# A change to a kernel

A Trainium2 kernel in Tile for eight cores. Each change is traced through the code before it is run; then its result is given, and at the end why.

## The inputs

From the reference program:

~~~python
kernel_name = 'mk_metaformer_d1_conv_nhwc384_1a5eb8'
_drawn_inputs = setup_float32
def setup_float32(seed: int = 0):
    np.random.seed(seed)
    _w = jnp.asarray
    def _rec_inputs():
        import jax
        import jax.numpy as jnp
        _gk = jax.random.key(0)
        x = -0.0005963 + 1.001 * jax.random.normal(jax.random.fold_in(_gk, 1), (8, 32, 32, 384), jnp.float32)
        return x
    x = _rec_inputs()
    def _L0_conv_setup():
        import jax, jax.numpy as jnp
        import numpy as np
        B, H, W, DIM = (8, 32, 32, 384)
        HEAD_DIM = 32
        NUM_HEADS = DIM // HEAD_DIM
        ATTN_DIM = NUM_HEADS * HEAD_DIM
        GP_NUM = 20
        key = jax.random.key(0)
        k1, k2, k3, k4 = jax.random.split(key, 4)
        x = jax.random.normal(k1, (B, H, W, DIM), dtype=jnp.float32)
        W_qkv = jax.random.normal(k2, (DIM, 3 * ATTN_DIM), dtype=jnp.float32) * DIM ** (-0.5)
        gp_w = jax.random.normal(k3, (GP_NUM, DIM), dtype=jnp.float32) * DIM ** (-0.5)
        t_param = jnp.ones((1,), dtype=jnp.float32)
        W_proj = jax.random.normal(k4, (ATTN_DIM, DIM), dtype=jnp.float32) * ATTN_DIM ** (-0.5)
        return {'x': x, 'W_qkv': W_qkv, 'gp_w': gp_w, 't_param': t_param, 'W_proj': W_proj}
    _L0_conv_all = _L0_conv_setup()
    _L0_conv_in = {k: v for k, v in _L0_conv_all.items() if k in ('W_qkv', 'gp_w', 't_param', 'W_proj', )}
    del _L0_conv_all
    def _L0_ffn_setup():
        import jax, jax.numpy as jnp
        import numpy as np
        D_MODEL = 384
        D_FF = 1536
        key = jax.random.key(0)
        k_x, k1, k2, k3, k4 = jax.random.split(key, 5)
        std = 0.02
        return {'x': jax.random.normal(k_x, (16, 2048, D_MODEL), dtype=jnp.float32), 'c_fc_1': std * jax.random.normal(k1, (1536, 32), dtype=jnp.float32), 'c_fc_2': std * jax.random.normal(k2, (1, 12), dtype=jnp.float32), 'c_proj_1': std * jax.random.normal(k3, (32, 1536), dtype=jnp.float32), 'c_proj_2': std * jax.random.normal(k4, (12, 1), dtype=jnp.float32)}
    _L0_ffn_all = _L0_ffn_setup()
    _L0_ffn_in = {k: v for k, v in _L0_ffn_all.items() if k in ('c_fc_1', 'c_fc_2', 'c_proj_1', 'c_proj_2', )}
    del _L0_ffn_all
    return {
        "x": x,
        "L0_conv_W_qkv": _L0_conv_in["W_qkv"],
        "L0_conv_gp_w": _L0_conv_in["gp_w"],
        "L0_conv_t_param": _L0_conv_in["t_param"],
        "L0_conv_W_proj": _L0_conv_in["W_proj"],
        "L0_ffn_c_fc_1": _L0_ffn_in["c_fc_1"],
        "L0_ffn_c_fc_2": _L0_ffn_in["c_fc_2"],
        "L0_ffn_c_proj_1": _L0_ffn_in["c_proj_1"],
        "L0_ffn_c_proj_2": _L0_ffn_in["c_proj_2"],
    }
def setup_float32(seed=0):
    import zlib
    import numpy as np
    out = dict(_drawn_inputs(seed))
    spreads = {}
    factors = {'L0_conv_gp_w': 8.0,
     'L0_ffn_c_fc_1': 8.0,
     'L0_ffn_c_fc_2': 8.0,
     'L0_ffn_c_proj_1': 8.0,
     'L0_ffn_c_proj_2': 8.0}
    for name, (base, spread) in spreads.items():
        noise = np.random.default_rng([zlib.crc32(name.encode()), seed]).standard_normal(out[name].shape)
        drawn = base * np.exp(spread * noise) if base else spread * noise
        out[name] = jnp.asarray(drawn.astype(out[name].dtype))
    for name, factor in factors.items():
        out[name] = (out[name] * factor).astype(out[name].dtype)
    return out
def setup_inputs():
    return {k: jnp.asarray(v).astype(jnp.bfloat16) for k, v in setup_float32(0).items()}
~~~

## The kernel

This version passes the check below. Lines that stand in the diff are not repeated here, as marked.

~~~python
from concourse import mybir
from concourse.masks import make_identity
from concourse.replica_groups import get_cc_xor_peer_info
BF = mybir.dt.bfloat16
F32 = mybir.dt.float32
AF = mybir.ActivationFunctionType
ALU = mybir.AluOpType
AX = mybir.AxisListType
NH = 12
# ... lines 10 to 72 stand in the diff
        nc.vector.reciprocal(rt[:], tf[:, 2:3])
        mv = sb.tile([128, NT, 2], F32, name="mv")
        rstd = sb.tile([128, NT], F32, name="rstd")
# ... lines 76 to 313 stand in the diff
                rank = arm.logical % 8
                if rank == 0:
# ... lines 316 to 329 stand in the diff
                    peer = get_cc_xor_peer_info(arm.logical, rank, node_id_4=arm.node_id_4)
                    for c in range(4):
                        ts = slice(2 * c, 2 * c + 2)
                        cc.remote_dma(outg[:, rank, ts, :], osb[:, ts, :], remote_sem=cc.sems[c], pid=peer.peer_pid,
                                      routing_id=peer.peer_routing_id, dma_engine_mask=peer.peer_dma_mask)
~~~

## The check

Each version is built for the chip and then run in the instruction-level simulator with its race detector on. The run must end, and the outputs must be finite and agree with the reference within bounds. A version can fail by a data race, a semaphore race, a deadlock, NaN or inf, wrong values, a read of memory that it has not written, or a refusal by the build. The simulator fills memory that was never written with NaN and refuses most reads of bytes that still belong to an earlier tile. Tile gives a tile its slot at its first write; tiles of one tag take their slots in the order in which the code first writes them, while other ready work may be reordered; a deadlock over slots is found when the kernel is built. The race detector takes semaphore waits and drains, with what follows from them, as order. Queue order serves between TensorE's matmuls and transposes, except in the row-tile case below; on another engine it does not order a compute instruction's write after an earlier compute instruction's read, whatever the distance. It also counts as data races, when nothing orders them, two engines on one PSUM bank and 32-partition quadrant, reads included; two matmuls from different row tiles of one tiling mode into one bank and quadrant; and two Pool instructions in which different Q7 cores both read or both write the same 16 partitions, the cores being counted from each operand's start partition. A wait on an engine's compute instruction covers its earlier compute instructions. Most reads of SBUF or PSUM bytes last written under another tensor's name are refused, padding included.

## Change 1, to the kernel above

~~~diff
--- before.py
+++ after.py
@@ -10,63 +10,62 @@
 NT = 8
 GP = 20
 SCALE = 32.0 ** -0.5
-LEAD = 4
+LEAD0 = 12
+LEAD = 14
+EARLY = 10
 def input_shard_spec():
     return {"x": (("core_a", "core_b", "hbm"), None, None, None)}
 def kernel(tc, ins, outs):
     nc = tc.nc
     x = ins["x"]
     out = outs[0]
-    sb = tc.sbuf_pool(name="sb", bufs=1)
-    ps = tc.psum_pool(name="ps", bufs=2)
-    with sb as sb, ps as ps, tc.sbuf_pool(name="wk", bufs=2) as wk:
-        def psm(dt=F32, name="m"):
-            return ps.tile([128, 512 if dt == F32 else 1024], dt, name=name, tag="m", bufs=2)
-        def pss(name="s"):
-            return ps.tile([128, 512], F32, name=name, tag="s", bufs=2)
-        def psg(dt=F32, name="g"):
-            return ps.tile([128, 1024 if dt == F32 else 2048], dt, name=name, tag="g", bufs=2)
-        xsb = sb.tile([128, NT, 384], BF, name="xsb")
+    with tc.sbuf_pool(name="sb", bufs=1) as sb, tc.psum_pool(name="ps", bufs=2) as ps, \
+            tc.sbuf_pool(name="wk", bufs=2) as wk:
+        def pst(tag, dt=F32):
+            n = 1024 if tag == "g" else 512
+            return ps.tile([128, n if dt == F32 else 2 * n], dt, name="ps_" + tag, tag=tag,
+                           bufs=2 if tag in "sg" else 1)
+        xsb = sb.tile([128, NT, 416], BF, name="xsb")
         xv = x[0].rearrange("h w c -> (h w) c").rearrange("(t p) c -> p t c", p=128)
+        tp = sb.tile([128, 1], BF, name="tp")
+        wx = sb.tile([128, 3, 1184], BF, name="wx")
+        gpin = sb.tile([GP, NH, 32], BF, name="gpin")
+        wpx = sb.tile([128, NH, 416], BF, name="wpx")
+        f1 = sb.tile([128, 12, 32], BF, name="f1")
+        p1 = sb.tile([32, 1536], BF, name="p1")
+        c2 = sb.tile([32, 12], BF, name="c2")
+        c2p = sb.tile([128, 12], BF, name="c2p")
         for t2 in range(4):
             eng = nc.sync if t2 % 2 == 0 else nc.scalar
-            eng.dma_start(out=xsb[:, 2 * t2:2 * t2 + 2, :], in_=xv[:, 2 * t2:2 * t2 + 2, :])
-        wx = sb.tile([128, 3, 1184], BF, name="wx")
+            eng.dma_start(out=xsb[:, 2 * t2:2 * t2 + 2, 0:384], in_=xv[:, 2 * t2:2 * t2 + 2, :])
+        nc.scalar.dma_start(out=tp[:], in_=ins["L0_conv_t_param"][:].unsqueeze(0).broadcast_to([128, 1]))
         nc.sync.dma_start(out=wx[:, :, 0:1152], in_=ins["L0_conv_W_qkv"].rearrange("(k p) c -> p k c", p=128))
-        gpin = sb.tile([GP, NH, 32], BF, name="gpin")
         nc.scalar.dma_start(out=gpin[:], in_=ins["L0_conv_gp_w"][:, :].flatten().rearrange("(h g d) -> g h d", h=NH, g=GP))
-        tp = sb.tile([128, 1], BF, name="tp")
-        nc.scalar.dma_start(out=tp[:], in_=ins["L0_conv_t_param"][:].unsqueeze(0).broadcast_to([128, 1]))
-        wpx = sb.tile([128, NH, 416], BF, name="wpx")
+        nc.sync.dma_start(out=c2[:], in_=ins["L0_ffn_c_fc_2"][:, :].broadcast_to([32, 12]))
+        nc.sync.dma_start(out=c2p[:], in_=ins["L0_ffn_c_proj_2"].rearrange("e o -> o e").broadcast_to([128, 12]))
         for q in range(4):
             nc.sync.dma_start(out=wpx[32 * q:32 * q + 32, :, 0:384],
                               in_=ins["L0_conv_W_proj"].rearrange("(h d) c -> d h c", d=32))
-        f1 = sb.tile([128, 12, 32], BF, name="f1")
         nc.sync.dma_start(out=f1[:], in_=ins["L0_ffn_c_fc_1"].rearrange("(i p) j -> p i j", p=128))
-        p1 = sb.tile([32, 1536], BF, name="p1")
         nc.sync.dma_start(out=p1[:], in_=ins["L0_ffn_c_proj_1"][:, :])
-        c2 = sb.tile([32, 12], BF, name="c2")
-        nc.sync.dma_start(out=c2[:], in_=ins["L0_ffn_c_fc_2"][:, :].broadcast_to([32, 12]))
-        c2p = sb.tile([32, 12], BF, name="c2p")
-        nc.sync.dma_start(out=c2p[:], in_=ins["L0_ffn_c_proj_2"].rearrange("e o -> o e").broadcast_to([32, 12]))
         ident = sb.tile([128, 128], BF, name="ident")
         make_identity(nc, ident[:])
+        mhalf = sb.tile([128, 4], F32, name="mhalf")
+        nc.gpsimd.memset(mhalf[:], -0.5)
         ones = sb.tile([128, 1], BF, name="ones")
-        nc.gpsimd.memset(ones[:], 1.0)
-        epst = sb.tile([128, 2], F32, name="epst")
-        nc.gpsimd.memset(epst[:, 0:1], 1e-6)
-        nc.gpsimd.memset(epst[:, 1:2], 1e-5)
+        nc.vector.memset(ones[:], 1.0)
         bd = sb.tile([128, 3, 4, GP], BF, name="bd")
-        nc.gpsimd.memset(bd[:], 0.0)
+        nc.vector.memset(bd[:], 0.0)
         gwt = sb.tile([128, NT, NH, 32], BF, name="gwt")
-        nc.gpsimd.memset(gwt[:], 0.0)
+        nc.gpsimd.memset(gwt[:, :, :, GP:32], 0.0)
         gwzt = sb.tile([128, 2, NT, 32], BF, name="gwzt")
-        nc.gpsimd.memset(gwzt[:], 0.0)
+        nc.gpsimd.memset(gwzt[:, :, :, GP:32], 0.0)
         tf = sb.tile([128, 4], F32, name="tf")
         nc.vector.tensor_scalar(tf[:, 0:1], tp[:], -1.0, None, ALU.mult)
         nc.vector.tensor_tensor(tf[:, 1:2], tp[:], tf[:, 0:1], ALU.min)
         nc.scalar.activation(tf[:, 1:2], tf[:, 1:2], AF.Exp)
         nc.scalar.activation(tf[:, 1:2], tf[:, 1:2], AF.Ln, bias=1.0)
+        nc.scalar.activation(tf[:, 3:4], tf[:, 1:2], AF.Exp)
         nc.vector.tensor_scalar(tf[:, 0:1], tp[:], 0.0, None, ALU.max)
         nc.vector.tensor_tensor(tf[:, 2:3], tf[:, 0:1], tf[:, 1:2], ALU.add)
         rt = sb.tile([128, 1], F32, name="rt")
@@ -76,238 +75,404 @@
         std = sb.tile([128, NT], F32, name="std")
         xh = sb.tile([128, NT, 384], BF, name="xh")
         for t in range(NT):
-            st = wk.tile([128, 6], F32, name="st")
-            nc.vector.bn_stats(st[:], xsb[:, t, :])
+            st = wk.tile([128, 6], F32, name="st", bufs=4)
+            nc.vector.bn_stats(st[:], xsb[:, t, 0:384])
             nc.vector.bn_aggr(mv[:, t, :], st[:])
-            if t % 2 == 1:
-                a = slice(t - 1, t + 1)
-                nc.scalar.activation(rstd[:, a], mv[:, a, 1], AF.Ln, bias=epst[:, 0:1])
-                nc.scalar.activation(std[:, a], rstd[:, a], AF.Exp, scale=0.5)
-                nc.scalar.activation(rstd[:, a], rstd[:, a], AF.Exp, scale=-0.5)
-                for u in (t - 1, t):
-                    nc.vector.tensor_scalar(xh[:, u, :], xsb[:, u, :], mv[:, u, 0:1], rstd[:, u:u + 1],
+            if t % 4 == 3:
+                a = slice(t - 3, t + 1)
+                nc.gpsimd.tensor_scalar(rstd[:, a], mv[:, a, 1], 1e-6, None, ALU.add)
+                nc.gpsimd.tensor_tensor(rstd[:, a], rstd[:, a], mhalf[:, 0:4], ALU.pow)
+                for u in range(t - 3, t + 1):
+                    nc.vector.tensor_scalar(xh[:, u, :], xsb[:, u, 0:384], mv[:, u, 0:1], rstd[:, u:u + 1],
                                             ALU.subtract, ALU.mult)
+        nc.vector.reciprocal(std[:], rstd[:])
         xT = sb.tile([128, 3, 1024], BF, name="xT")
         for kc in range(3):
-            p = psm(BF, "xTp")
+            p = pst(["s", "s", "z"][kc], BF)
             for t in range(NT):
                 nc.tensor.transpose(p[:, t * 128:(t + 1) * 128], xh[:, t, kc * 128:(kc + 1) * 128], ident[:])
-            (nc.vector.tensor_copy if kc != 1 else nc.scalar.copy)(xT[:, kc, :], p[:])
-        pg = psm(BF, "gpp")
+            if kc == 1:
+                nc.scalar.copy(xT[:, kc, :], p[:])
+            else:
+                nc.vector.tensor_copy(xT[:, kc, :], p[:])
+        pg = pst("p", BF)
         for Q in range(3):
             nc.tensor.transpose(pg[:, Q * 32:Q * 32 + GP], gpin[:, 4 * Q:4 * Q + 4, :].rearrange("g h d -> g (h d)"),
                                 ident[0:GP, 0:GP])
-        for Q in range(3):
-            for j in range(4):
-                nc.vector.tensor_copy(bd[32 * j:32 * j + 32, Q, j, :], pg[32 * j:32 * j + 32, Q * 32:Q * 32 + GP])
-        qkT = sb.tile([128, 3, 2, 1024], BF, name="qkT", tag="big12", bufs=1)
-        def qk_proj(Q):
-            for w in range(2):
-                p = psg(name="qkp")
-                for half in range(2):
-                    for kc in range(3):
-                        nc.tensor.matmul(p[:, half * 512:half * 512 + 512],
-                                         lhsT=wx[:, kc, w * 384 + Q * 128:w * 384 + Q * 128 + 128],
-                                         rhs=xT[:, kc, half * 512:half * 512 + 512],
-                                         start=(kc == 0), stop=(kc == 2))
-                if w == 0:
-                    nc.scalar.copy(qkT[:, Q, w, :], p[:])
-                else:
-                    nc.vector.tensor_copy(qkT[:, Q, w, :], p[:])
+        for j in range(4):
+            r = slice(32 * j, 32 * j + 32)
+            nc.vector.tensor_copy(bd[r, :, j, :], pg[r, 0:96].rearrange("p (q g) -> p q g", q=3)[:, :, 0:GP])
+        qkT = sb.tile([128, 3328], F32, name="qkT", tag="big", bufs=1)
+        qkv_ = qkT[:].bitcast(BF)[:, 0:6144].rearrange("p (q w n) -> p q w n", q=3, w=2)
+        def qk_half(Q, w, half, tag, eng, p=None, po=0):
+            if p is None:
+                p = pst(tag)
+            for kc in range(3):
+                nc.tensor.matmul(p[:, po:po + 512], lhsT=wx[:, kc, w * 384 + Q * 128:w * 384 + Q * 128 + 128],
+                                 rhs=xT[:, kc, half * 512:half * 512 + 512], start=(kc == 0), stop=(kc == 2))
+            d = qkv_[:, Q, w, half * 512:half * 512 + 512]
+            if eng == "a":
+                nc.scalar.copy(d, p[:, po:po + 512])
+            else:
+                nc.vector.tensor_copy(d, p[:, po:po + 512])
         E = {}
         Z = {}
         GT = {}
+        GZ = {}
+        D = {}
+        PVP = {}
+        VV = {}
+        rz = sb.tile([128, NH, NT], F32, name="rz")
         gwT = sb.tile([128, 3, 1024], BF, name="gwT")
         vsb = sb.tile([128, NT, 384], BF, name="vsb")
         outT = sb.tile([128, NH, 256], BF, name="outT")
-        def e_tile(h, mt):
+        def s_half(h, mt, half):
             Q, j = h // 4, h % 4
             r = slice(32 * j, 32 * j + 32)
-            e = wk.tile([128, 1024], BF, name="E", tag="E", bufs=26)
-            E[h, mt] = e
+            if half == 0:
+                E[h, mt] = wk.tile([128, 1024], BF, name="E", tag="E", bufs=25)
+            p = pst("s")
+            nc.tensor.matmul(p[:], lhsT=qkv_[r, Q, 1, mt * 128:mt * 128 + 128],
+                             rhs=qkv_[r, Q, 0, half * 512:half * 512 + 512], start=True, stop=True)
+            nc.scalar.activation(E[h, mt][:, half * 512:half * 512 + 512], p[:], AF.Exp, scale=SCALE)
+        def z_part(h, mt):
             if mt == 0:
-                Z[h] = psm(name="Z")
-            for half in range(2):
-                p = pss()
-                nc.tensor.matmul(p[:], lhsT=qkT[r, Q, 1, mt * 128:mt * 128 + 128],
-                                 rhs=qkT[r, Q, 0, half * 512:half * 512 + 512], start=True, stop=True)
-                nc.scalar.activation(e[:, half * 512:half * 512 + 512], p[:], AF.Exp, scale=SCALE)
+                Z[h] = pst("z")
             for nt in range(NT):
-                nc.tensor.matmul(Z[h][:, nt:nt + 1], lhsT=e[:, nt * 128:nt * 128 + 128], rhs=ones[:],
+                nc.tensor.matmul(Z[h][:, nt:nt + 1], lhsT=E[h, mt][:, nt * 128:nt * 128 + 128], rhs=ones[:],
                                  start=(mt == 0 and nt == 0), stop=(mt == NT - 1), skip_group_check=True)
-        def z_chain(h):
-            Q, j = h // 4, h % 4
-            rz = wk.tile([128, NT], F32, name="rz")
-            nc.vector.reciprocal(rz[:], Z[h][:, 0:NT])
+        def z_rec(h):
+            nc.vector.reciprocal(rz[:, h, :], Z[h][:, 0:NT])
             gz = gwzt[:, h % 2, :, :]
-            nc.gpsimd.tensor_tensor(gz[:, :, 0:GP], gwt[:, :, h, 0:GP], rz[:].unsqueeze(2).to_broadcast([128, NT, GP]),
-                                    ALU.mult)
-            p = psm(BF, "gzp")
+            nc.gpsimd.tensor_tensor(gz[:, :, 0:GP], gwt[:, :, h, 0:GP],
+                                    rz[:, h, :].unsqueeze(2).to_broadcast([128, NT, GP]), ALU.mult)
+        def z_tr(h):
+            j = h % 4
             r = slice(32 * j, 32 * j + 32)
+            p = pst("s", BF)
             for nt in range(NT):
-                nc.tensor.transpose(p[r, nt * 128:nt * 128 + 128], gz[:, nt, :], ident[:])
-            g = wk.tile([128, 1024], BF, name="gzT", bufs=2)
-            nc.scalar.copy(g[r, :], p[r, :])
-            GT[h] = g
-        D = {}
-        def m_tile(h, mt):
+                nc.tensor.transpose(p[r, nt * 128:nt * 128 + 128], gwzt[:, h % 2, nt, :], ident[:])
+            GT[h] = wk.tile([128, 1024], BF, name="gzT", bufs=2)
+            nc.scalar.copy(GT[h][r, :], p[r, :])
+        def g_half(h, mt, half):
             Q, j = h // 4, h % 4
             r = slice(32 * j, 32 * j + GP)
+            if half == 0:
+                GZ[h, mt] = pst("g")
+            nc.tensor.matmul(GZ[h, mt][:, half * 512:half * 512 + 512], lhsT=gwT[r, Q, mt * 128:mt * 128 + 128],
+                             rhs=GT[h][r, half * 512:half * 512 + 512], start=True, stop=True)
+        def ttr(h, mt):
             if mt == 0:
-                D[h] = wk.tile([128, NT], F32, name="D", bufs=2)
-            p = psg()
-            for half in range(2):
-                nc.tensor.matmul(p[:, half * 512:half * 512 + 512], lhsT=gwT[r, Q, mt * 128:mt * 128 + 128],
-                                 rhs=GT[h][r, half * 512:half * 512 + 512], start=True, stop=True)
+                D[h] = wk.tile([128, NT], F32, name="D", bufs=3)
             e = E[h, mt]
-            nc.vector.tensor_tensor_reduce(out=e[:], in0=p[:], in1=e[:], scale=1.0, scalar=0.0, op0=ALU.mult,
+            nc.vector.tensor_tensor_reduce(out=e[:], in0=GZ[h, mt][:], in1=e[:], scale=1.0, scalar=1e-8, op0=ALU.mult,
                                            op1=ALU.add, accum_out=D[h][:, mt:mt + 1])
-        def pv(h):
-            rd = wk.tile([128, NT], F32, name="rd", bufs=2)
-            nc.vector.tensor_scalar(rd[:], D[h][:], 1e-8, None, ALU.add)
-            nc.vector.reciprocal(rd[:], rd[:])
-            vv = wk.tile([128, NT, 32], BF, name="vv", bufs=2)
-            nc.gpsimd.tensor_tensor(vv[:], vsb[:, :, 32 * h:32 * h + 32], rd[:].unsqueeze(2).to_broadcast([128, NT, 32]),
-                                    ALU.mult)
-            p = psm(name="pv")
-            for mt in range(NT):
-                for q in range(4):
-                    nc.tensor.matmul(p[32 * q:32 * q + 32, 0:256], lhsT=vv[:, mt, :],
-                                     rhs=E[h, mt][:, q * 256:q * 256 + 256], start=(mt == 0), stop=(mt == NT - 1),
-                                     tile_position=(0, 32 * q), skip_group_check=True)
-            nc.scalar.copy(outT[:, h, :], p[:, 0:256])
-        def gw_logits(Q):
-            for t in range(NT):
-                pl = psm(name="lg")
-                nc.tensor.matmul(pl[:, 0:80], lhsT=qkT[:, Q, 0, t * 128:t * 128 + 128], rhs=bd[:, Q, :, :].rearrange("p j g -> p (j g)"),
-                                 start=True, stop=True)
-                lg = wk.tile([128, 4, GP], BF, name="lge")
-                nc.scalar.activation(lg[:].rearrange("p j g -> p (j g)"), pl[:, 0:80], AF.Exp, scale=rt[:])
-                s = wk.tile([128, 4], F32, name="lgs")
-                nc.vector.reduce_sum(s[:], lg[:], axis=AX.X)
-                nc.vector.reciprocal(s[:], s[:])
-                nc.gpsimd.tensor_tensor(gwt[:, t, 4 * Q:4 * Q + 4, 0:GP], lg[:], s[:].unsqueeze(2).to_broadcast([128, 4, GP]),
-                                        ALU.mult)
-            p = psm(BF, "gwp")
+        def vprep(h, a, b):
+            rd = wk.tile([128, NT], F32, name="rd", bufs=3)
+            n = b - a
+            nc.vector.reciprocal(rd[:, 0:n], D[h][:, a:b])
+            vv = wk.tile([128, 4, 32], BF, name="vv", bufs=3)
+            nc.gpsimd.tensor_tensor(vv[:, 0:n, :], vsb[:, a:b, 32 * h:32 * h + 32],
+                                    rd[:, 0:n].unsqueeze(2).to_broadcast([128, n, 32]), ALU.mult)
+            for m in range(a, b):
+                VV[h, m] = vv[:, m - a, :]
+        def pv(h, mt):
+            if mt == 0:
+                PVP[h] = pst("p")
+            for q in range(4):
+                nc.tensor.matmul(PVP[h][32 * q:32 * q + 32, 0:256], lhsT=VV[h, mt],
+                                 rhs=E[h, mt][:, q * 256:q * 256 + 256], start=(mt == 0), stop=(mt == NT - 1),
+                                 tile_position=(0, 32 * q), skip_group_check=True)
+        def pv_evac(h):
+            nc.scalar.copy(outT[:, h, :], PVP[h][:, 0:256])
+        LGE = {}
+        def lg_part(Q, half, p=None, po=0):
+            if p is None:
+                p = pst("s")
+            for u in range(4):
+                t = 4 * half + u
+                nc.tensor.matmul(p[:, po + u * 80:po + u * 80 + 80], lhsT=qkv_[:, Q, 0, t * 128:t * 128 + 128],
+                                 rhs=bd[:, Q, :, :].rearrange("p j g -> p (j g)"), start=True, stop=True,
+                                 skip_group_check=True)
+            lg = wk.tile([128, 16, GP], BF, name="lge")
+            nc.scalar.activation(lg[:].rearrange("p a g -> p (a g)"), p[:, po:po + 320], AF.Exp, scale=rt[:])
+            LGE[Q, half] = lg
+        gsum = sb.tile([128, 3, 2, 16], F32, name="gsum")
+        def lg_norm(Q, half):
+            lg = LGE[Q, half]
+            s = gsum[:, Q, half, :]
+            nc.vector.reduce_sum(s, lg[:], axis=AX.X)
+            nc.vector.reciprocal(s, s)
+            nc.gpsimd.tensor_tensor(gwt[:, 4 * half:4 * half + 4, 4 * Q:4 * Q + 4, 0:GP],
+                                    lg[:].rearrange("p (t j) g -> p t j g", t=4),
+                                    s.rearrange("p (t j) -> p t j", t=4).unsqueeze(3).to_broadcast([128, 4, 4, GP]), ALU.mult)
+        def lg_tr(Q, eng):
+            p = pst("s", BF)
             for t in range(NT):
                 nc.tensor.transpose(p[:, t * 128:t * 128 + 128],
                                     gwt[:, t, 4 * Q:4 * Q + 4, :].rearrange("p j g -> p (j g)"), ident[:])
-            nc.vector.tensor_copy(gwT[:, Q, :], p[:])
+            if eng == "a":
+                nc.scalar.copy(gwT[:, Q, :], p[:])
+            else:
+                nc.vector.tensor_copy(gwT[:, Q, :], p[:])
         K1 = sb.tile([32, 32, 12], BF, name="K1")
-        K2 = sb.tile([32, 32, 12], BF, name="K2")
+        K2 = sb.tile([128, 32, 12], BF, name="K2")
+        cs = sb.tile([32, 1], F32, name="cs")
         nc.gpsimd.affine_select(out=K1[:], in_=c2[:].unsqueeze(1).to_broadcast([32, 32, 12]), pattern=[[-1, 32], [0, 12]],
                                 compare_op=ALU.is_equal, fill=0.0, base=0, channel_multiplier=1)
-        nc.gpsimd.affine_select(out=K2[:], in_=c2p[:].unsqueeze(1).to_broadcast([32, 32, 12]), pattern=[[-1, 32], [0, 12]],
-                                compare_op=ALU.is_equal, fill=0.0, base=0, channel_multiplier=1)
-        cs = sb.tile([32, 1], F32, name="cs")
-        nc.vector.reduce_sum(cs[:], c2[:], axis=AX.X)
-        nc.vector.tensor_scalar(cs[:], cs[:], 1.0 / 384.0, None, ALU.mult)
-        nc.vector.tensor_scalar(K1[:], K1[:], cs[:], None, ALU.subtract)
-        pm = psm(BF, "pm")
-        for kc in range(3):
-            nc.tensor.transpose(pm[:, kc * 32:kc * 32 + 32], K1[:].rearrange("p j e -> p (j e)")[:, kc * 128:kc * 128 + 128],
-                                ident[0:32, 0:32])
-        nc.vector.tensor_copy(wx[:, :, 1152:1184], pm[:, 0:96].rearrange("p (k j) -> p k j", k=3))
-        seq = [(h, mt) for h in range(NH) for mt in range(NT)]
-        state = {"e": 0}
-        def emit_e(n):
-            while state["e"] < min(n, len(seq)):
-                h, mt = seq[state["e"]]
-                e_tile(h, mt)
-                state["e"] += 1
-                if mt == NT - 1:
-                    z_chain(h)
-        qk_proj(0)
-        gw_logits(0)
-        xm = sb.tile([128, NT, 32], F32, name="xm")
-        for t in range(NT):
-            p = psm(name="vp")
+        def make_m():
+            nc.vector.reduce_sum(cs[:], c2[:], axis=AX.X)
+            nc.vector.tensor_scalar(cs[:], cs[:], 1.0 / 384.0, None, ALU.mult)
+            nc.vector.tensor_scalar(K1[:], K1[:], cs[:], None, ALU.subtract)
+            pm = pst("p", BF)
             for kc in range(3):
-                nc.tensor.matmul(p[:, 0:416], lhsT=xT[:, kc, t * 128:t * 128 + 128], rhs=wx[:, kc, 768:1184],
-                                 start=(kc == 0), stop=(kc == 2))
-            nc.vector.tensor_copy(vsb[:, t, :], p[:, 0:384])
-            nc.vector.tensor_scalar(xm[:, t, :], p[:, 384:416], std[:, t:t + 1], None, ALU.mult)
-        qk_proj(1)
-        qk_proj(2)
-        gw_logits(1)
-        gw_logits(2)
-        f1T = sb.tile([32, 1536], BF, name="f1T")
-        pf = psg(BF, "pf")
-        for i in range(12):
-            nc.tensor.transpose(pf[0:32, i * 128:i * 128 + 128], f1[:, i, :], ident[:])
-        nc.vector.tensor_copy(f1T[:], pf[0:32, 0:1536])
+                nc.tensor.transpose(pm[:, kc * 32:kc * 32 + 32],
+                                    K1[:].rearrange("p j e -> p (j e)")[:, kc * 128:kc * 128 + 128], ident[0:32, 0:32])
+            nc.vector.tensor_copy(wx[:, :, 1152:1184], pm[:, 0:96].rearrange("p (k j) -> p k j", k=3))
+        p = pst("g")
+        qk_half(0, 0, 0, None, "a", p, 0)
+        qk_half(0, 0, 1, None, "v", p, 512)
+        p = pst("g")
+        qk_half(0, 1, 0, None, "a", p, 0)
+        qk_half(0, 1, 1, None, "v", p, 512)
+        make_m()
+        def e_full(e):
+            h, mt = divmod(e, NT)
+            s_half(h, mt, 0)
+            s_half(h, mt, 1)
+            if e >= 1:
+                z_part(*divmod(e - 1, NT))
+        for e in range(0, 5):
+            e_full(e)
+        lgp = pst("g")
+        for half in range(2):
+            lg_part(0, half, lgp, 512 * half)
+        for half in range(2):
+            lg_norm(0, half)
+        for t2 in range(4):
+            p = pst("g")
+            for u in range(2):
+                t = 2 * t2 + u
+                for kc in range(3):
+                    nc.tensor.matmul(p[:, u * 512:u * 512 + 416], lhsT=xT[:, kc, t * 128:t * 128 + 128],
+                                     rhs=wx[:, kc, 768:1184], start=(kc == 0), stop=(kc == 2))
+            pv3 = p[:].rearrange("p (u c) -> p u c", u=2)
+            nc.vector.tensor_copy(vsb[:, 2 * t2:2 * t2 + 2, :], pv3[:, :, 0:384])
+            for u in range(2):
+                t = 2 * t2 + u
+                nc.vector.tensor_scalar(xsb[:, t, 384:416], pv3[:, u, 384:416], std[:, t:t + 1], None, ALU.mult)
+            if t2 == 0:
+                lg_tr(0, "v")
+            e_full(5 + t2)
+        z_rec(0)
+        e_full(9)
+        z_tr(0)
+        for e in range(10, LEAD0):
+            e_full(e)
+        f1T = sb.tile([64, 6, 128], BF, name="f1T")
         p1T = sb.tile([128, 12, 32], BF, name="p1T")
-        pf2 = psm(BF, "pf2")
-        for i in range(12):
-            nc.tensor.transpose(pf2[:, i * 32:i * 32 + 32], p1[:, i * 128:i * 128 + 128], ident[0:32, 0:32])
-        nc.vector.tensor_copy(p1T[:].rearrange("p i j -> p (i j)"), pf2[:, 0:384])
-        def wpm(hs):
-            for h in hs:
-                pw = psm(BF, "wpT")
+        WPT = wk.tile([128, 3, 384], BF, name="wpT", bufs=1)
+        def x_f1():
+            p = pst("s", BF)
+            for k in range(6):
+                nc.tensor.transpose(p[0:64, k * 128:k * 128 + 128], f1[:, 2 * k:2 * k + 2, :].rearrange("p i j -> p (i j)"),
+                                    ident[:])
+            nc.scalar.copy(f1T[:].rearrange("p k i -> p (k i)"), p[0:64, 0:768])
+        def x_p1():
+            p = pst("s", BF)
+            for i in range(12):
+                nc.tensor.transpose(p[:, i * 32:i * 32 + 32], p1[:, i * 128:i * 128 + 128], ident[0:32, 0:32])
+            nc.scalar.copy(p1T[:].rearrange("p i j -> p (i j)"), p[:, 0:384])
+        def x_wpt(kc):
+            p = pst("s", BF)
+            for h in range(NH):
+                nc.tensor.transpose(p[:, h * 32:h * 32 + 32], wpx[0:32, h, kc * 128:kc * 128 + 128], ident[0:32, 0:32])
+            nc.scalar.copy(WPT[:, kc, :], p[:, 0:384])
+        WPP = {}
+        def x_wpm(part):
+            if part == 0:
+                WPP["p"] = pst("s")
+            p = WPP["p"]
+            for h in range(6 * part, 6 * part + 6):
                 for kc in range(3):
-                    nc.tensor.transpose(pw[:, kc * 128:kc * 128 + 128], wpx[:, h, kc * 128:kc * 128 + 128], ident[:])
-                wt = wk.tile([128, 3, 128], BF, name="wt")
-                nc.scalar.copy(wt[:].rearrange("p k c -> p (k c)"), pw[:, 0:384])
-                pw2 = psm(name="wpM")
-                for kc in range(3):
-                    nc.tensor.matmul(pw2[:, 0:32], lhsT=wt[:, kc, :], rhs=wx[:, kc, 1152:1184], start=(kc == 0), stop=(kc == 2))
-                nc.scalar.copy(wpx[:, h, 384:416], pw2[:, 0:32])
-        wpm(range(NH))
-        emit_e(8 + LEAD)
-        for h in range(NH):
-            for mt in range(NT):
-                m_tile(h, mt)
-                emit_e(8 * h + mt + 8 + LEAD + 1)
-            pv(h)
-        t32 = sb.tile([128, NT, 384], F32, name="t32", tag="big12", bufs=1)
-        yr = sb.tile([128, NT, 32], F32, name="yr")
+                    for q in range(4):
+                        nc.tensor.matmul(p[32 * q:32 * q + 32, h * 32:h * 32 + 32], lhsT=WPT[:, kc, 32 * h:32 * h + 32],
+                                         rhs=wx[:, kc, 1152:1184], start=(h == 0 and kc == 0), stop=(kc == 2),
+                                         tile_position=(0, 32 * q), skip_group_check=True)
+            if part == 1:
+                nc.scalar.copy(wpx[:, :, 384:416], p[:, 0:384].rearrange("p (h j) -> p h j", h=NH))
+        def x_k2():
+            for r in range(4):
+                rr = slice(32 * r, 32 * r + 32)
+                nc.gpsimd.affine_select(out=K2[rr], in_=c2p[rr].unsqueeze(1).to_broadcast([32, 32, 12]),
+                                        pattern=[[-1, 32], [0, 12]], compare_op=ALU.is_equal, fill=0.0, base=0,
+                                        channel_multiplier=1)
+        dummy = sb.tile([128, 1], F32, name="dummy")
+        t32 = {}
+        def x_gelu_table():
+            nc.scalar.activation(dummy[:], tf[:, 3:4], AF.Gelu)
+        PA = {}
+        def x_proj(pair, part):
+            ts = [(0, 2), (4, 6), (1, 3), (5, 7)][pair]
+            if not t32:
+                t32["t"] = sb.tile([128, 3328], F32, name="t32", tag="big", bufs=1)
+            if part == 0:
+                for t in ts:
+                    PA[t] = pst("s")
+            for h in range(5 * part, 5 * part + 5):
+                for t in ts:
+                    q = t // 2
+                    nc.tensor.matmul(PA[t][:, 0:416], lhsT=outT[32 * q:32 * q + 32, h, (t % 2) * 128:(t % 2) * 128 + 128],
+                                     rhs=wpx[32 * q:32 * q + 32, h, :], start=(h == 0), stop=False, skip_group_check=True)
+            if part == 1:
+                for t in ts:
+                    nc.tensor.matmul(PA[t][:, 0:416], lhsT=ident[:], rhs=xsb[:, t, :], start=False, stop=True,
+                                     skip_group_check=True)
+                    nc.scalar.copy(t32["t"][:, t * 416:t * 416 + 416], PA[t][:, 0:416])
+        extras = {}
+        def add(s, f, *a):
+            extras.setdefault(s, []).append((f, a))
+        sidx = 2
+        for w in range(2):
+            for half in range(2):
+                add(sidx, qk_half, 1, w, half, "s", "a")
+                sidx += 2
+        add(10, lg_part, 1, 0)
+        add(11, lg_part, 1, 1)
+        add(12, lg_norm, 1, 0)
+        add(13, lg_norm, 1, 1)
+        add(16, lg_tr, 1, "v")
+        sidx = 20
+        for w in range(2):
+            for half in range(2):
+                add(sidx, qk_half, 2, w, half, "s", "a")
+                sidx += 3
+        add(34, lg_part, 2, 0)
+        add(35, lg_part, 2, 1)
+        add(36, lg_norm, 2, 0)
+        add(37, lg_norm, 2, 1)
+        add(41, lg_tr, 2, "v")
+        add(44, x_k2)
+        add(49, x_f1)
+        add(51, x_p1)
+        add(57, x_wpt, 0)
+        add(59, x_wpt, 1)
+        add(61, x_wpt, 2)
+        add(65, x_wpm, 0)
+        add(65, x_wpm, 1)
+        add(84, x_gelu_table)
+        for pair in range(4):
+            add(87 + 2 * pair, x_proj, pair, 0)
+            add(88 + 2 * pair, x_proj, pair, 1)
+        NS = NH * NT
+        emitted = LEAD0
+        zdone = LEAD0 - 2
+        later = {}
+        def at(s, f, *a):
+            later.setdefault(s, []).append((f, a))
+        with tc.manual_schedule():
+            for s in range(NS + 4):
+                want = min(NS, LEAD0 + s + 1 + min(LEAD - LEAD0, (s + 1) // 2))
+                es = list(range(emitted, want))
+                emitted = max(emitted, want)
+                if s < NS:
+                    h, mt = divmod(s, NT)
+                    for half in range(2):
+                        if es:
+                            s_half(*divmod(es[0], NT), half)
+                        g_half(h, mt, half)
+                    for e in es[1:]:
+                        for half in range(2):
+                            s_half(*divmod(e, NT), half)
+                    ttr(h, mt)
+                    if mt == 3:
+                        at(s + 1, vprep, h, 0, 4)
+                        for m in range(4):
+                            at(s + 3 + m // 2, pv, h, m)
+                    if mt == 7 and h < NH - 1:
+                        at(s + 1, vprep, h, 4, 8)
+                        for m in range(4):
+                            at(s + 3 + m // 2, pv, h, 4 + m)
+                        at(s + 5, pv_evac, h)
+                    if h == NH - 1 and mt in (5, 6, 7):
+                        a = {5: 4, 6: 6, 7: 7}[mt]
+                        at(s + 1, vprep, h, a, mt + 1)
+                        for m in range(a, mt + 1):
+                            at(s + 2, pv, h, m)
+                        if mt == 7:
+                            at(s + 2, pv_evac, h)
+                while zdone + 1 < NS and (zdone + 1 <= emitted - 3 or emitted == NS):
+                    zdone += 1
+                    zh, zm = divmod(zdone, NT)
+                    z_part(zh, zm)
+                    if zm == NT - 1:
+                        at(s + 1, z_rec, zh)
+                        at(s + 3, z_tr, zh)
+                    if emitted == NS and zdone < NS - 1:
+                        break
+                for f, a in later.pop(s, []):
+                    f(*a)
+                for f, a in extras.pop(s, []):
+                    f(*a)
+        assert not later and not extras, (later, extras)
+        tt = t32["t"]
         mv2 = sb.tile([128, NT, 2], F32, name="mv2")
         rs2 = sb.tile([128, NT], F32, name="rs2")
-        yb = sb.tile([128, NT, 32], BF, name="yb")
-        yT = sb.tile([32, 1024], BF, name="yT")
-        zT = sb.tile([32, 1024], BF, name="zT")
+        yb = sb.tile([128, NT, 2, 32], BF, name="yb")
+        yT = sb.tile([64, 1024], BF, name="yT")
+        zT = sb.tile([128, 1024], BF, name="zT")
         osb = xh
         outg = sb.tile([128, 8, NT, 384], BF, name="outg")
-        for t in range(NT):
-            q = t // 2
-            p = psm(name="prj") if t % 2 else pss(name="prj2")
-            for h in range(NH):
-                nc.tensor.matmul(p[:, 0:416], lhsT=outT[32 * q:32 * q + 32, h, (t % 2) * 128:(t % 2) * 128 + 128],
-                                 rhs=wpx[32 * q:32 * q + 32, h, :], start=(h == 0), stop=(h == NH - 1))
-            nc.vector.tensor_tensor(t32[:, t, :], p[:, 0:384], xsb[:, t, :], ALU.add)
-            nc.vector.tensor_tensor(yr[:, t, :], p[:, 384:416], xm[:, t, :], ALU.add)
-            st = wk.tile([128, 6], F32, name="st")
-            nc.vector.bn_stats(st[:], t32[:, t, :])
-            nc.vector.bn_aggr(mv2[:, t, :], st[:])
-        nc.scalar.activation(rs2[:], mv2[:, :, 1], AF.Ln, bias=epst[:, 1:2])
-        nc.scalar.activation(rs2[:], rs2[:], AF.Exp, scale=-0.5)
-        py = psm(BF, "py")
-        for t in range(NT):
-            nc.vector.tensor_scalar(yb[:, t, :], yr[:, t, :], rs2[:, t:t + 1], None, ALU.mult)
-            nc.tensor.transpose(py[0:32, t * 128:t * 128 + 128], yb[:, t, :], ident[:])
-        nc.vector.tensor_copy(yT[:], py[0:32, :])
-        for c in range(4):
+        def t_proj(c):
+            pp = []
+            for t in (2 * c, 2 * c + 1):
+                q = t // 2
+                p = pst("s")
+                for h in range(EARLY, NH):
+                    nc.tensor.matmul(p[:, 0:416], lhsT=outT[32 * q:32 * q + 32, h, (t % 2) * 128:(t % 2) * 128 + 128],
+                                     rhs=wpx[32 * q:32 * q + 32, h, :], start=(h == EARLY), stop=(h == NH - 1))
+                tv = tt[:, t * 416:t * 416 + 416]
+                nc.vector.tensor_tensor(tv, p[:, 0:416], tv, ALU.add)
+                st = wk.tile([128, 6], F32, name="st", bufs=4)
+                nc.vector.bn_stats(st[:], tv[:, 0:384])
+                nc.vector.bn_aggr(mv2[:, t, :], st[:])
+            a = slice(2 * c, 2 * c + 2)
+            nc.gpsimd.tensor_scalar(rs2[:, a], mv2[:, a, 1], 1e-5, None, ALU.add)
+            nc.gpsimd.tensor_tensor(rs2[:, a], rs2[:, a], mhalf[:, 0:2], ALU.pow)
+            py = pst("z", BF)
+            for t in (2 * c, 2 * c + 1):
+                nc.vector.tensor_scalar(yb[:, t, :, :], tt[:, t * 416 + 384:t * 416 + 416].unsqueeze(1).to_broadcast([128, 2, 32]),
+                                        rs2[:, t:t + 1], None, ALU.mult)
+                nc.tensor.transpose(py[0:64, (t % 2) * 128:(t % 2) * 128 + 128], yb[:, t, :, :].rearrange("p r j -> p (r j)"),
+                                    ident[:])
+            nc.vector.tensor_copy(yT[:, c * 256:c * 256 + 256], py[0:64, 0:256])
+        def t_ffn(c):
             cc_ = slice(c * 256, c * 256 + 256)
-            pz = psm(name="pz")
-            for i4 in range(3):
-                p = psg(name="fg")
-                for i in range(4):
-                    ii = i4 * 4 + i
-                    nc.tensor.matmul(p[:, i * 256:i * 256 + 256], lhsT=f1T[:, ii * 128:ii * 128 + 128], rhs=yT[:, cc_],
-                                     start=True, stop=True)
-                hT = wk.tile([128, 1024], BF, name="hT", bufs=3)
-                nc.scalar.activation(hT[:], p[:], AF.Gelu)
-                for i in range(4):
-                    ii = i4 * 4 + i
-                    nc.tensor.matmul(pz[0:32, 0:256], lhsT=p1T[:, ii, :], rhs=hT[:, i * 256:i * 256 + 256],
-                                     start=(ii == 0), stop=(ii == 11))
-            nc.scalar.copy(zT[:, cc_], pz[0:32, 0:256])
-            for u in range(2):
-                t = 2 * c + u
-                po = pss(name="po")
+            pz = pst("p")
+            for u in range(3):
+                p = pst("g")
+                for b in range(2):
+                    for r in range(2):
+                        nc.tensor.matmul(p[:, r * 512 + b * 256:r * 512 + b * 256 + 256],
+                                         lhsT=f1T[32 * r:32 * r + 32, 2 * u + b, :], rhs=yT[32 * r:32 * r + 32, cc_],
+                                         start=True, stop=True, skip_group_check=True)
+                hT = wk.tile([128, 2, 2, 256], BF, name="hT", bufs=3)
+                nc.scalar.activation(hT[:].rearrange("p r b n -> p (r b n)"), p[:], AF.Gelu)
+                for r in range(2):
+                    for b in range(2):
+                        w = 2 * r + b
+                        nc.tensor.matmul(pz[32 * w:32 * w + 32, 0:256], lhsT=p1T[:, 2 * (2 * u + b) + r, :], rhs=hT[:, r, b, :],
+                                         start=(u == 0), stop=(u == 2), tile_position=(0, 32 * w), skip_group_check=True)
+            nc.vector.tensor_copy(zT[:, cc_], pz[:, 0:256])
+            for t in (2 * c, 2 * c + 1):
+                po = pst("s")
                 nc.tensor.matmul(po[:, 0:384], lhsT=zT[:, t * 128:t * 128 + 128], rhs=K2[:].rearrange("p j e -> p (j e)"),
                                  start=True, stop=True)
-                nc.vector.tensor_tensor(osb[:, t, :], po[:, 0:384], t32[:, t, :], ALU.add)
+                nc.vector.tensor_tensor(osb[:, t, :], po[:, 0:384], tt[:, t * 416:t * 416 + 384], ALU.add)
+        for c in range(4):
+            t_proj(c)
+        for c in range(4):
+            t_ffn(c)
         ov = out.rearrange("b h w c -> b (h w) c").rearrange("b (t p) c -> b p t c", p=128)
         with tc.collective(replica_groups=[list(range(8))], shared_outs=[outg[:]], sems=4) as cc:
             for arm in tc.SwitchCoreId([mybir.EngineType.Pool, mybir.EngineType.SP]):
@@ -316,14 +481,12 @@
                     cc.wait_entry_barrier(synchronizes=[])
                     for c in range(4):
                         ts = slice(2 * c, 2 * c + 2)
-                        nc.sync.dma_start(out=ov[0, :, ts, :], in_=osb[:, ts, :])
-                    for c in range(4):
-                        ts = slice(2 * c, 2 * c + 2)
                         inc = 0
                         for r in range(1, 8):
                             me = get_cc_xor_peer_info(arm.logical ^ r, r, node_id_4=arm.node_id_4)
                             inc += bin(me.peer_dma_mask).count("1")
                         cc.wait_inc(cc.sems[c], inc, acquire=[outg[:, r, ts, :] for r in range(1, 8)])
+                        nc.sync.dma_start(out=ov[0, :, ts, :], in_=osb[:, ts, :])
                         for r in range(1, 8):
                             nc.sync.dma_start(out=ov[r, :, ts, :], in_=outg[:, r, ts, :])
                 else:
~~~

### Trace

1. Hunks in order.
 - Constants: LEAD0 12, LEAD 14, EARLY 10.
 - PSUM tags: "s" 2×1 bank, "g" 2×2 banks, "z" 1, "p" 1. `xsb` widens to 416 columns and `c2p`, `K2` grow to 128 partitions.
 - `rstd` now comes from Pool `pow` with `mhalf`. The memsets are split between Pool and DVE.
 - `qkT` and `t32` share tag "big". E is split into halves with 25 slots. `z_rec`, `z_tr`, `vprep`, `pv` and `lg_*` become separate parts.
 - `manual_schedule` loop with `later` and `extras`.
 - `x_k2` builds K2 by four Pool instructions at partitions 0, 32, 64 and 96.
 - The tail uses two row tiles for the first FFN matmul and four column tiles for the second. On rank 0, the local store moves after each `wait_inc`.

2. Space. PSUM: 2+4+1+1 = 8 banks, exactly all. SBUF per partition: the `sb` tiles add up to about 139,680 bytes (`outg` 49,152, `big` 13,312, `wpx` 9,984). The `wk` tiles add up to about 66,112 (E 25×2,048 = 51,200, `hT` 6,144, `gzT` 4,096). That is 205,792 against about 212,800, so it fits.

3. Are all bytes written before being read? `gwt[..., GP:32]` is memset and 0:GP comes from `lg_norm`. `lg_tr(1)` at s=16 follows `lg_norm` at 12 and 13. `xsb[:, t, 384:416]` is written in the t2 loop for t=0..7 before the identity matmul at s=88. `wpx[:, :, 384:416]` is written at s=65 and read from s=87. No gap is found.

4. E slots. From s=3 the loop has emitted s+15 tiles. At s=8h+2 the oldest live tile is 8(h-1)+4, so 8h+17-(8h-4) = 21 are live. At s=8h+6 the oldest is 8h, again 21. `bufs=25` covers both.

5. Tag "s" with `x_proj` holding both slots from part 0 to part 1: part 0 of pair 0 runs at s=87. The last E is emitted at s=81 (81+15 = 96). `zdone` reaches 95 at s=83, so `z_tr(11)` is at s=86. Nothing asks for "s" between 87 and 88, and the pairs then alternate. `t32` is first written at s=88, after the last `qkv_` read at s=81.

6. Tag "z", one slot. At s=3 `z_part(1, 7)` runs and `at(s + 1, z_rec, zh)` queues `z_rec(1)` for s=4. At s=4 the `while` loop emits `z_part(2, 0)` before `later.pop` emits `z_rec(1)`. Can the reuse block its own release? `z_part(2, 0)` is on TensorE and waits for `z_rec(1)` on DVE. DVE's preceding instruction is `ttr(0, 4)`, fed by `g_half` calls emitted before `z_part(2, 0)`. No cycle between engines exists if the order is kept per engine. How strictly `manual_schedule` orders across engines is not printed, so a residual deadlock risk stays.

7. Tag "p": PVP[h] lives from s=8h+6 to 8h+12 and the next begins at 8h+14. For h=11, pieces end at s=97, inside `range(NS + 4)`. The `vv` slots (3): tiles of s=92, 94, 95 and 96; the fourth waits for the pv at 95, which precedes it. GT(h+1) is written at 8h+6 while GT(h) is live, two of two slots.

8. PSUM rows and bits. In `t_ffn`, row tile r writes column `r * 512 + ...`, so each row tile has its own bank. `x_proj` keeps one q per PA[t]; the identity matmul uses the full array, another mode. In `x_wpm`, `start=(h == 0 and kc == 0)` clears each quadrant's bits for the whole bank once; later columns overwrite and then accumulate, as the Trainium skill states for `first_mm`. `Z` uses the same idiom.

9. FFN arithmetic: `f1T` row block r of slot 2u+b holds chunk 2(2u+b)+r, and `p1T` is indexed the same way. Four quadrants of `pz` are summed by K=128 against K2 repeated four times. The values match.

10. Pool instructions. All printed Pool operations but `x_k2` start at partition 0. `x_k2` runs `nc.gpsimd.affine_select(out=K2[rr], in_=c2p[rr]...` with rr = 32r..32r+31. With cores counted from the operand's start partition, r=1 has cores 0 and 1 read and write partitions 32–63. A 128-partition operation has cores 2 and 3 there. What stands beside it at s=44? `z_rec(6)` falls at 8·6-4 = 44 and `vprep(5, 0, 4)` at 43+1 = 44. Both are in `later`, popped before `extras`, so the `gz` product and the `vv` product precede the four affine_selects on Pool.

11. Does a wait separate them? The affine_selects need only `c2p`, a DMA issued at the start. K2 has no earlier accessor, and neither `gz` nor `vv` is touched, so no dependency yields a wait on the earlier Pool instructions. The Trainium skill states that consecutive Pool instructions are no barrier between Q7 cores: core 0 may start r=1 while core 2 still works on `vv` in partitions 32–47. The bytes differ, but the check's rule names partitions and counts read with read, which is a rule about partition access and not shared bytes. Nothing printed closes this. The next Pool operation, `vprep(5, 4, 8)` at s=48, waits on DVE's `rd`.

12. Remaining places. The `rs2` and `rstd` Pool chains have same-core partitions and dependencies that Tile tracks. GpSimd touches no PSUM. The moved rank-0 store reads `osb` after waits unrelated to it; `osb`'s DVE writes are tracked by Tile.

13. Weighing. The unordered Pool pair in step 10 exists on the fixed schedule at s=44 and would be met in the simulator. The tag "z" inversion of step 6 is only possible trouble and appears harmless per engine. The forecast is a data race between `vprep`'s or `gz`'s full-width product and the offset `affine_select` of `x_k2`; a byte-only reading of the rule would let the version pass.

Verdict before the run: it fails with a data race (chance of passing: 40 in 100).

### Result

The version passed the check.

## Why change 1 passed

A near version was refused by the build:

~~~text
AssertionError: matmul: the stationary operand (lhsT) lowers to [[1152, 128], [0, 4], [1, 32]], which must be a [K, M] pattern with exactly one free dimension (got 3 dims including the partition dim); slice or rearrange lhsT so its free dims merge (the compiler back end: "RHS AP can only have one free dimension")
~~~

From that version to this one:

~~~diff
--- before.py
+++ after.py
@@ -289,12 +289,17 @@
                 nc.tensor.transpose(p[:, h * 32:h * 32 + 32], wpx[0:32, h, kc * 128:kc * 128 + 128], ident[0:32, 0:32])
             nc.scalar.copy(WPT[:, kc, :], p[:, 0:384])
-        def x_wpm():
-            p = pst("s")
-            for h in range(NH):
+        WPP = {}
+        def x_wpm(part):
+            if part == 0:
+                WPP["p"] = pst("s")
+            p = WPP["p"]
+            for h in range(6 * part, 6 * part + 6):
                 for kc in range(3):
-                    nc.tensor.matmul(p[:, h * 32:h * 32 + 32],
-                                     lhsT=WPT[:, kc, 32 * h:32 * h + 32].unsqueeze(1).to_broadcast([128, 4, 32]),
-                                     rhs=wx[:, kc, 1152:1184], start=(h == 0 and kc == 0), stop=(kc == 2), skip_group_check=True)
-            nc.scalar.copy(wpx[:, :, 384:416], p[:, 0:384].rearrange("p (h j) -> p h j", h=NH))
+                    for q in range(4):
+                        nc.tensor.matmul(p[32 * q:32 * q + 32, h * 32:h * 32 + 32], lhsT=WPT[:, kc, 32 * h:32 * h + 32],
+                                         rhs=wx[:, kc, 1152:1184], start=(h == 0 and kc == 0), stop=(kc == 2),
+                                         tile_position=(0, 32 * q), skip_group_check=True)
+            if part == 1:
+                nc.scalar.copy(wpx[:, :, 384:416], p[:, 0:384].rearrange("p (h j) -> p h j", h=NH))
         def x_k2():
             for r in range(4):
@@ -354,9 +359,10 @@
         add(59, x_wpt, 1)
         add(61, x_wpt, 2)
-        add(65, x_wpm)
+        add(65, x_wpm, 0)
+        add(65, x_wpm, 1)
         add(84, x_gelu_table)
         for pair in range(4):
-            add(85 + 2 * pair, x_proj, pair, 0)
-            add(86 + 2 * pair, x_proj, pair, 1)
+            add(87 + 2 * pair, x_proj, pair, 0)
+            add(88 + 2 * pair, x_proj, pair, 1)
         NS = NH * NT
         emitted = LEAD0
~~~

The near version died in the builder on one operand rule, stated by the message: a matmul's lhsT must be "a [K, M] pattern with exactly one free dimension". Its `WPT[:, kc, 32 * h:32 * h + 32].unsqueeze(1).to_broadcast([128, 4, 32])` lowers to `[[1152, 128], [0, 4], [1, 32]]`, two free dimensions, and a step-0 dimension cannot merge with a step-1 one.

This version passes `lhsT=WPT[:, kc, 32 * h:32 * h + 32]`, one free dimension of 32. The fourfold copy now comes from `for q in range(4)`, writing `p[32 * q:32 * q + 32, ...]` with `tile_position=(0, 32 * q)`.

The accumulation stays right. The four matmuls share K=128 and differ in column tile, so they are not different row tiles. `start=(h == 0 and kc == 0)` comes once per q; by the PSUM page it clears that bank's bits in that quadrant only. Later h columns find clear bits and overwrite, then kc 1 and 2 add. Part 1 reuses `WPP["p"]` and does not restart, since h begins at 6.

The diff also moves `x_proj` from 85 to 87. Why is not shown by the message.

The trace in hindsight. Steps 11 and 13 went wrong. Step 10 rightly set `x_k2`'s `out=K2[rr], in_=c2p[rr]` beside the `vv` and `gz` products, and step 11 closed on "Nothing printed closes this". The offset core counting is right, and the pair is adjacent in issue, but the absence of a wait there was assumed. Step 11 looked only for dependencies of `x_k2` on those products; it did not settle whether Tile itself puts a wait between Pool instructions whose cores differ. The pass shows that the detector found the pair ordered or did not meet it; which of the two is not shown, and the pass settles nothing about the chip. Step 13 then took a mere possibility as a pair that "would be met in the simulator".

Step 8 visited `x_wpm` and gave the right accumulation reason, but no step examined lhsT's free dimensions. Step 6 left a deadlock open: `z_part(2, 0)` needs `z_rec(1)`, which needs only Z[1], finished at s=3, so DVE can run it after `ttr(0, 4)` and the `reciprocal` of `vprep(0, 0, 4)`. Step 6 missed that `reciprocal`: it was queued for s=4 before `z_rec(1)`, so `ttr(0, 4)` is not the instruction directly in front.

Step 12 speaks of the rank-0 store as reading `osb` "after waits". By default `cc.wait_inc` only declares the count and holds no engine; later accesses to the acquired `outg` slices wait for it, and the `osb` store is no such access, so no `wait_inc` holds the `osb` store itself.

To carry over. When a matmul's stationary operand is replicated or reshaped, lower its pattern by hand and count the free dimensions: a `to_broadcast` dimension of step 0 beside a step-1 dimension makes two, which the builder refuses.
